# A change to a kernel

A Trainium2 kernel in Tile for eight cores. Each change is traced through the code before it is run; then its result is given, and at the end why.

## The inputs

From the reference program:

~~~python
kernel_name = 'mk_xattn_ffn_d1_seqx_r4_ca4cc9'
~~~

The reference program's inputs, by name, type and shape, before any split over the cores:

~~~text
x: bfloat16 [2, 512, 256]
ctx_1024: bfloat16 [2, 1024, 256]
L0_xattn_W_Q: bfloat16 [256, 256]
L0_xattn_b_Q: bfloat16 [256]
L0_xattn_W_K: bfloat16 [256, 256]
L0_xattn_b_K: bfloat16 [256]
L0_xattn_W_V: bfloat16 [256, 256]
L0_xattn_b_V: bfloat16 [256]
L0_xattn_W_O: bfloat16 [256, 256]
L0_xattn_b_O: bfloat16 [256]
L0_ffn_router_w: bfloat16 [8, 256]
L0_ffn_router_bias: bfloat16 [8]
L0_ffn_sw1: bfloat16 [256, 512]
L0_ffn_sw3: bfloat16 [256, 512]
L0_ffn_sw2: bfloat16 [512, 256]
L0_ffn_ew1: bfloat16 [8, 256, 256]
L0_ffn_ew2: bfloat16 [8, 256, 256]
~~~

## The kernel

This version passes the check below.

~~~python
import numpy as np
from concourse import bass, mybir
from concourse.libnrt import PhysicalAddress, get_dma_mask_from_physical, logical_to_physical_core_id
BF = mybir.dt.bfloat16
FH = mybir.dt.float16
F32 = mybir.dt.float32
I32 = mybir.dt.int32
ACT = mybir.ActivationFunctionType
ALU = mybir.AluOpType
AX = mybir.AxisListType
ET = mybir.EngineType
P = 128
Q2 = P // 2
H = 16
DK = 16
DV = DK + 1
D = 256
FK = 2 * D
FV = 2 * H * DV
GROUPS = [list(range(8))]
BOUND_SQ = (4.0 * 60.0) ** 2
def input_shard_spec():
    return {
        "x": ("core_a", ("core_b", "hbm"), None),
        "ctx_1024": ("core_a", ("core_b", "hbm"), None),
    }
def arm_phys(arm, r):
    base = arm.logical - arm.logical % 8
    phys = logical_to_physical_core_id(base + r, arm.node_id_4)
    return PhysicalAddress.from_phys(phys, node_id=arm.node_id_4)
def kernel(tc, ins, outs):
    nc = tc.nc
    out = outs[0]
    x = ins["x"][0]
    ctx = ins["ctx_1024"][0]
    W = {k: ins["L0_xattn_W_" + k] for k in "QKVO"}
    bias = {k: ins["L0_xattn_b_" + k] for k in "QKVO"}
    rw, rb = ins["L0_ffn_router_w"], ins["L0_ffn_router_bias"]
    sw1, sw3, sw2 = ins["L0_ffn_sw1"], ins["L0_ffn_sw3"], ins["L0_ffn_sw2"]
    ew1, ew2 = ins["L0_ffn_ew1"], ins["L0_ffn_ew2"]
    with (
        tc.sbuf_pool(name="sb", bufs=1) as sb,
        tc.sbuf_pool(name="wk", bufs=2) as wk,
        tc.psum_pool(name="pss", bufs=2) as pss,
        tc.psum_pool(name="psw", bufs=3) as psw,
        tc.psum_pool(name="psa", bufs=1) as psa,
    ):
        gath = [sb.tile([P, 3, D], BF, name="gath0"), sb.tile([P, 4, D], BF, name="gath1")]
        final = sb.tile([P, D], BF, name="final")
        ko = sb.tile([P, FK], BF, name="ko")
        vo = sb.tile([P, FV], BF, name="vo")
        kp = sb.tile([P, 3, FK], BF, name="kp")
        vp = sb.tile([P, 3, FV], BF, name="vp")
        body(tc, nc, sb, wk, pss, psw, psa, gath, final, ko, vo, kp, vp, x, ctx, W, bias,
             rw, rb, sw1, sw3, sw2, ew1, ew2)
        nc.sync.dma_start(out[0, 0:P, :], final[:])
        nc.scalar.dma_start(out[0, P:4 * P, :].rearrange("(r p) d -> p r d", p=P), gath[0][:])
        nc.sync.dma_start(out[1].rearrange("(r p) d -> p r d", p=P), gath[1][:])
def body(tc, nc, sb, wk, pss, psw, psa, gath, final, ko, vo, kp, vp, x, ctx, W, bias,
         rw, rb, sw1, sw3, sw2, ew1, ew2):
    order = tc.manual_schedule(engines={ET.PE, ET.Activation, ET.DVE, ET.Pool})
    with order:
        x_sb = sb.tile([P, D], BF, name="x_sb")
        ctxn = sb.tile([P, 2, D], BF, name="ctxn")
        wn = {k: sb.tile([P, 2, D], BF, name="wn" + k) for k in "QKVO"}
        def wload(eng, k):
            eng.dma_start(wn[k][:], W[k].rearrange("(n p) d -> p n d", p=P))
        bq = sb.tile([P, 2], BF, name="bq")
        bk = sb.tile([P, 2], BF, name="bk")
        nc.sync.dma_start(x_sb[:], x[:, :])
        wload(nc.scalar, "Q")
        nc.sync.dma_start(ctxn[:], ctx.rearrange("(n p) d -> p n d", p=P))
        wload(nc.scalar, "K")
        with nc.allow_non_contiguous_dma(reason="small bias columns"):
            nc.sync.dma_start(bk[:], bias["K"].rearrange("(c p) -> p c", p=P))
            nc.sync.dma_start(bq[:], bias["Q"].rearrange("(c p) -> p c", p=P))
        wload(nc.sync, "V")
        nc.scalar.preload_act_table_set("natural_log_exp_and_others")
        scr = sb.tile([P, P], BF, name="scr")
        nc.vector.memset(scr[:], 0.0)
        eps = sb.tile([P, 1], F32, name="eps")
        nc.vector.memset(eps[:], 1e-5)
        ident = sb.tile([P, P], BF, name="ident")
        nc.gpsimd.memset(ident[:], 1.0)
        nc.gpsimd.affine_select(ident[:], ident[:], pattern=[[1, P]], compare_op=ALU.is_equal,
                                fill=0.0, base=0, channel_multiplier=-1)
        hm = sb.tile([P, 8], BF, name="hm")
        nc.gpsimd.memset(hm[:], 1.0)
        nc.gpsimd.affine_select(hm[:], hm[:], pattern=[[-DK, 8]], compare_op=ALU.is_ge,
                                fill=0.0, base=0, channel_multiplier=1)
        nc.gpsimd.affine_select(hm[:], hm[:], pattern=[[DK, 8]], compare_op=ALU.is_ge,
                                fill=0.0, base=DK - 1, channel_multiplier=-1)
        hmf = sb.tile([P, 8, P], BF, name="hmf")
        nc.vector.tensor_copy(hmf[:], hm[:].unsqueeze(2).to_broadcast([P, 8, P]))
        idh = sb.tile([P, P], FH, name="idh")
        nc.gpsimd.tensor_copy(idh[:], ident[:])
        kvo_v = vo[:].rearrange("p (k h d) -> p k h d", k=2, h=H)
        nc.gpsimd.memset(kvo_v[:, :, :, DK:DV], 1.0)
        kv_cc = tc.collective(replica_groups=GROUPS, shared_outs=[kp[:], vp[:]], sems=6)
        cc = kv_cc.__enter__()
        bo_b = sb.tile([P, D], BF, name="bo_b")
        bv_b = sb.tile([P, D], BF, name="bv_b")
        nc.gpsimd.dma_start(bv_b[:], bias["V"].rearrange("(o d) -> o d", o=1).to_broadcast([P, D]))
        nc.gpsimd.dma_start(bo_b[:], bias["O"].rearrange("(o d) -> o d", o=1).to_broadcast([P, D]))
        rwn = sb.tile([8, D], BF, name="rwn")
        nc.gpsimd.dma_start(rwn[:], rw[:, :])
        rb_b = sb.tile([P, 8], BF, name="rb_b")
        nc.gpsimd.dma_start(rb_b[:], rb.rearrange("(o d) -> o d", o=1).to_broadcast([P, 8]))
        sw1_sb = sb.tile([P, 2, 512], BF, name="sw1_sb")
        sw3_sb = sb.tile([P, 2, 512], BF, name="sw3_sb")
        sw2_sb = sb.tile([P, 4, D], BF, name="sw2_sb")
        ew1_sb = sb.tile([P, 8, 2, D], BF, name="ew1_sb")
        ew2_sb = sb.tile([P, 8, 2, D], BF, name="ew2_sb")
        wload(nc.sync, "O")
        nc.sync.dma_start(sw1_sb[:], sw1.rearrange("(k p) h -> p k h", p=P))
        nc.sync.dma_start(sw3_sb[:], sw3.rearrange("(k p) h -> p k h", p=P))
        def transposes(dst, src, idt):
            nc.tensor.transpose(dst, src, idt)
        def dummy(n):
            ps = pss.tile([P, 4, P], F32, name="ps_d", tag="s")
            for _ in range(n):
                nc.tensor.matmul(ps[:], lhsT=scr[:], rhs=scr[:].unsqueeze(1).to_broadcast([P, 4, P]),
                                 start=True, stop=True)
        wT = {k: sb.tile([P, 2, D], BF, name="wT" + k) for k in "QKV"}
        def wtrans(k):
            ps = pss.tile([P, 2, D], BF, name="ps_wv", tag="s") if k == "V" else psw.tile([P, 2, D], BF, name="ps_wt", tag="w")
            for oc in range(2):
                for ic in range(2):
                    nc.tensor.transpose(ps[:, ic, oc * P:(oc + 1) * P], wn[k][:, oc, ic * P:(ic + 1) * P], ident[:])
            return ps
        dummy(6)
        st = sb.tile([P, 6], F32, name="st")
        mv = sb.tile([P, 2], F32, name="mv")
        rs = sb.tile([P, 1], F32, name="rs")
        nc.vector.bn_stats(st[:], x_sb[:])
        nc.vector.bn_aggr(mv[:], st[:])
        nc.scalar.activation(rs[:], mv[:, 1:2], ACT.Ln, bias=eps[:], scale=1.0)
        nc.scalar.activation(rs[:], rs[:], ACT.Exp, bias=0.0, scale=-0.5)
        nc.scalar.copy(wT["Q"][:], wtrans("Q")[:])
        xn = sb.tile([P, D], FH, name="xn")
        nc.vector.tensor_scalar(xn[:], x_sb[:], mv[:, 0:1], rs[:], op0=ALU.subtract, op1=ALU.mult)
        psc = psw.tile([P, 2, D], BF, name="ps_ct", tag="w")
        for ic in range(2):
            for j in range(2):
                nc.tensor.transpose(psc[:, ic, j * P:(j + 1) * P], ctxn[:, j, ic * P:(ic + 1) * P], ident[:])
        ctxT = sb.tile([P, 2, D], BF, name="ctxT")
        nc.vector.tensor_copy(ctxT[:], psc[:])
        psx = psw.tile([P, 2, P], FH, name="ps_xt", tag="w")
        for ic in range(2):
            nc.tensor.transpose(psx[:, ic, :], xn[:, ic * P:(ic + 1) * P], idh[:])
        xnT = sb.tile([P, 2, P], FH, name="xnT")
        nc.scalar.copy(xnT[:], psx[:])
        nc.vector.tensor_copy(wT["K"][:], wtrans("K")[:])
        def kproj(oc, k0, k1):
            ps = psw.tile([P, k1 - k0], F32, name="ps_k", tag="w")
            for ic in range(2):
                nc.tensor.matmul(ps[:], lhsT=wT["K"][:, ic, oc * P:(oc + 1) * P],
                                 rhs=ctxT[:, ic, k0:k1], start=ic == 0, stop=ic == 1)
            if oc == 0:
                nc.scalar.activation(ko[:, k0:k1], ps[:], ACT.Identity, bias=bk[:, 0:1], scale=1.0)
            else:
                nc.vector.tensor_scalar(ko[:, D:2 * D], ps[:], bk[:, 1:2], None, op0=ALU.add)
        qT = sb.tile([P, 2, P], BF, name="qT")
        psq = psw.tile([P, 2, P], F32, name="ps_q", tag="w")
        for oc in range(2):
            for ic in range(2):
                nc.tensor.matmul(psq[:, oc, :], lhsT=wT["Q"][:, ic, oc * P:(oc + 1) * P],
                                 rhs=xnT[:, ic, :], start=ic == 0, stop=ic == 1)
            nc.scalar.activation(qT[:, oc, :], psq[:, oc, :], ACT.Identity, bias=bq[:, oc:oc + 1], scale=1.0)
            if oc == 0:
                kproj(0, 0, P)
        qbd = sb.tile([P, 2, 2, 8, Q2], BF, name="qbd")
        def qblock(oc, a):
            qs = slice(a * Q2, a * Q2 + Q2)
            nc.vector.tensor_tensor(qbd[:, oc, a], qT[:, oc:oc + 1, qs].to_broadcast([P, 8, Q2]),
                                    hmf[:, :, qs], op=ALU.mult)
        kproj(0, P, D)
        psv_t = wtrans("V")
        qblock(0, 0)
        qblock(0, 1)
        nc.vector.tensor_copy(wT["V"][:], psv_t[:])
        qblock(1, 0)
        qblock(1, 1)
        def kslot(s):
            return ko[:] if s == 0 else kp[:, s - 1, :]
        def vslot(s):
            return (vo[:] if s == 0 else vp[:, s - 1, :]).rearrange("p (k h d) -> p k h d", k=2, h=H)
        def tile_of(s, kb, c):
            return [(c, 0), (c, 1)] if s == 0 else [(0, c), (1, c)]
        def scores(s, kb, c, split=None):
            big = pss.tile([P, 2, 8, Q2], F32, name="ps_s", tag="s")
            units = tile_of(s, kb, c)
            def kt(oc, rows):
                return kslot(s)[rows, oc * D + kb * P:oc * D + (kb + 1) * P]
            if split:
                halves = [split[0].tile([P, 8, Q2], F32, name="ps_4", tag=split[1])[:], big[:, 1]]
                pts = []
                for (oc, a), half in zip(units, halves):
                    nc.tensor.matmul(half, lhsT=kt(oc, slice(0, P)), rhs=qbd[:, oc, a], start=True, stop=True)
                for half in halves:
                    pts.append(wk.tile([P, 8, Q2], BF, name="pt4", bufs=4)[:])
                    nc.scalar.activation(pts[-1], half, ACT.Exp, bias=0.0, scale=0.25)
                return [[pt[:, 2 * j:2 * j + 2, :] for j in range(4)] for pt in pts]
            big = big[:].rearrange("p r (u h) q -> p r u h q", u=2)
            for oc, a in units:
                for r in range(2):
                    rows, hs = slice(r * 64, r * 64 + 64), slice(r * 4, r * 4 + 4)
                    u = a if s == 0 else oc
                    nc.tensor.matmul(big[:, r, u], lhsT=kt(oc, rows), rhs=qbd[rows, oc, a, hs, :], start=True, stop=True)
            pt = wk.tile([P, 2, 2, 4, Q2], BF, name="pt8", bufs=4)
            nc.scalar.activation(pt[:], big, ACT.Exp, bias=0.0, scale=0.25)
            return [[pt[:, j // 2, u, 2 * (j % 2):2 * (j % 2) + 2, :] for j in range(4)] for u in range(2)]
        def pv(s, kb, c, pts):
            vv = vslot(s)
            for (oc, a), pt in zip(tile_of(s, kb, c), pts):
                for j in range(4):
                    h = oc * 8 + 2 * j
                    nc.tensor.matmul(av[a][:, h // 2, :, :], lhsT=pt[j], rhs=vv[:, kb, h:h + 2, :],
                                     start=s == 0 and kb == 0 and h == 0, stop=s == 3 and kb == 1, skip_group_check=True)
        pend = [(0, 0, 0, scores(0, 0, 0, (psa, "a")))]
        av = [psw.tile([P, 8, 2, DV], F32, name="av0", tag="w"), psa.tile([P, 8, 2, DV], F32, name="av1", tag="a")]
        kproj(1, 0, D)
        pend.append((0, 1, 0, scores(0, 1, 0)))
        psv = psw.tile([P, 2, D], F32, name="ps_v", tag="w")
        for j in range(2):
            for ic in range(2):
                nc.tensor.matmul(psv[:, j, :], lhsT=ctxT[:, ic, j * P:(j + 1) * P],
                                 rhs=wT["V"][:, ic, :], start=ic == 0, stop=ic == 1)
        nc.vector.tensor_tensor(kvo_v[:, :, :, 0:DK], psv[:].rearrange("p j (h d) -> p j h d", h=H),
                                bv_b[:].rearrange("p (o h d) -> p o h d", o=1, h=H).to_broadcast([P, 2, H, DK]), op=ALU.add)
        xb = sb.tile([P, D], F32, name="xb")
        xbc = sb.tile([P, D], F32, name="xbc")
        xh = sb.tile([P, D], BF, name="xh")
        xl = sb.tile([P, D], BF, name="xl")
        stb = sb.tile([P, 6], F32, name="stb")
        mvb = sb.tile([P, 2], F32, name="mvb")
        cmat = sb.tile([P, 2, D], BF, name="cmat")
        woc = sb.tile([P, 2, D], FH, name="woc")
        woT = sb.tile([P, 2, D], BF, name="woT")
        rwT = sb.tile([P, 2, 8], BF, name="rwT")
        rbt = sb.tile([P, 8], F32, name="rbt")
        iota8 = sb.tile([P, 8], F32, name="iota8")
        onesv = sb.tile([P, P], BF, name="onesv")
        ones1 = sb.tile([P, P], BF, name="ones1")
        def prep_pool():
            nc.gpsimd.memset(cmat[:], -1.0 / D)
            for c in range(2):
                nc.gpsimd.affine_select(cmat[:, c, :], cmat[:, c, :], pattern=[[1, D]], compare_op=ALU.not_equal,
                                        fill=1.0 - 1.0 / D, base=-c * P, channel_multiplier=-1)
            nc.gpsimd.memset(onesv[:], 1.0 / D)
            nc.gpsimd.memset(ones1[:], 1.0)
            nc.gpsimd.iota(iota8[:], pattern=[[1, 8]], base=0, channel_multiplier=0,
                           allow_small_or_imprecise_dtypes=True)
        prep_pool()
        for arm in tc.SwitchCoreId([ET.Pool], n=512):
            rank = arm.logical % 8
            grp = rank - rank % 4
            for i, (own, peer) in enumerate(((ko, kp), (vo, vp))):
                for d in range(1, 4):
                    dst = arm_phys(arm, grp + (rank + d) % 4)
                    mask = get_dma_mask_from_physical(arm.pa.phys, dst.phys)
                    cc.remote_dma(peer[:, d - 1, :], own[:], remote_sem=cc.sems[3 * i + d - 1],
                                  pid=dst.pnc, routing_id=dst.rid, dma_engine_mask=mask)
            for i, peer in enumerate((kp, vp)):
                for s in range(3):
                    src = arm_phys(arm, grp + (rank - s - 1) % 4)
                    m = get_dma_mask_from_physical(src.phys, arm.pa.phys)
                    cc.wait_inc(cc.sems[3 * i + s], bin(m).count("1"), acquire=[peer[:, s, :]])
        kv_cc.__exit__(None, None, None)
        for g in gath:
            nc.gpsimd.memset(g[:], 0.0)
        with tc.collective(replica_groups=GROUPS, shared_outs=[g[:] for g in gath], sems=2, stream="gather") as cc:
            nc.sync.dma_start(sw2_sb[:], sw2.rearrange("(k p) h -> p k h", p=P))
            nc.gpsimd.tensor_tensor(xb[:], x_sb[:], bo_b[:], op=ALU.add)
            for s in range(3):
                nc.gpsimd.tensor_copy(ew1_sb[0:1, 0, 0, s:s + 1], vp[0:1, s, 0:1])
            nc.gpsimd.tensor_copy(ew2_sb[0:1, 0, 0, 0:1], vp[0:1, 2, 0:1])
            for t, src in ((ew1_sb, ew1), (ew2_sb, ew2)):
                nc.sync.dma_start(t[:].rearrange("p e k h -> p (e k) h"), src.rearrange("e (k p) h -> p (e k) h", p=P))
            def prep_a():
                nc.vector.bn_stats(stb[:], xb[:])
                nc.vector.bn_aggr(mvb[:], stb[:])
                nc.gpsimd.tensor_scalar(xbc[:], xb[:], mvb[:, 0:1], None, op0=ALU.subtract)
                nc.gpsimd.tensor_copy(xh[:], xbc[:])
                nc.gpsimd.tensor_tensor(xl[:], xbc[:], xh[:], op=ALU.subtract)
            pieces = {}
            wo_p = sb.tile([P, 2, 2, P], BF, name="wo_p")
            def prep_w():
                for par in range(2):
                    nc.vector.tensor_copy(wo_p[:, :, par, :].rearrange("p o (j i) -> p o j i", i=DK),
                                          wn["O"][:].rearrange("p o (j a i) -> p o j a i", a=2, i=DK)[:, :, :, par, :])
            def prep_b(jc, oc):
                if oc == 0:
                    pieces["wo"] = psw.tile([P, D], F32, name="ps_wo", tag="w")
                ps = pieces["wo"]
                nc.tensor.matmul(ps[:], lhsT=wo_p[:, oc, jc, :], rhs=cmat[:, oc, :],
                                 start=oc == 0, stop=oc == 1)
                if oc == 1:
                    nc.vector.tensor_copy(woc[:, jc, :], ps[:])
            def prep_c():
                ps = psw.tile([P, 2, 8], BF, name="ps_rw", tag="w")
                for c in range(2):
                    nc.tensor.transpose(ps[:, c, :], rwn[:, c * P:(c + 1) * P], ident[0:8, 0:8])
                nc.vector.tensor_scalar(rwT[:], ps[:], -1.0, None, op0=ALU.mult)
                nc.vector.scalar_tensor_tensor(rbt[:], iota8[:], -(2.0 ** -22), rb_b[:], op0=ALU.mult, op1=ALU.add)
            def prep_d(oc):
                if oc == 0:
                    pieces["wt"] = psw.tile([P, 2, D], BF, name="ps_wt", tag="w")
                ps = pieces["wt"]
                for jc in range(2):
                    nc.tensor.transpose(ps[:, jc, oc * P:(oc + 1) * P], wo_p[:, oc, jc, :], ident[:])
                if oc == 1:
                    nc.vector.tensor_copy(woT[:], ps[:])
            blk = sb.tile([P, P], BF, name="blk")
            kmx = sb.tile([P, 2, 5], F32, name="kmx")
            sqs = {}
            def norm_sq(s):
                w = P if s == 4 else D
                sq = wk.tile([P, 2, D], BF, name="sqn", bufs=2)
                sh = wk.tile([P, 2, P], BF, name="sqh", bufs=2)
                sqs[s] = so = wk.tile([P, 2, P // 2], BF, name="sqo", bufs=5)
                if s == 4:
                    nc.vector.tensor_copy(blk[:].rearrange("p (h i) -> p h i", h=8), hmf[:, :, 0:DK])
                    kk = qT[:]
                else:
                    kk = kslot(s).rearrange("p (a b) -> p a b", a=2)
                nc.vector.tensor_tensor(sq[:, :, 0:w], kk, kk, op=ALU.mult)
                if s == 4:
                    nc.vector.tensor_tensor(so[:], sq[:, :, 0:w // 2], sq[:, :, w // 2:w], op=ALU.max)
                else:
                    nc.vector.tensor_tensor(sh[:], sq[:, :, 0:w // 2], sq[:, :, w // 2:w], op=ALU.max)
                    nc.vector.tensor_tensor(so[:], sh[:, :, 0:w // 4], sh[:, :, w // 4:w // 2], op=ALU.max)
            def norm_max(s):
                ps = psw.tile([P, 2, P // 2], F32, name="ps_n", tag="w")
                nc.tensor.matmul(ps[:], lhsT=blk[:], rhs=sqs[s][:], start=True, stop=True)
                nc.vector.reduce_max(kmx[:, :, s], ps[:], axis=AX.X)
            okc = sb.tile([P, 2], BF, name="okc")
            oki = sb.tile([P, 1], I32, name="oki")
            km = sb.tile([P, 2], F32, name="km")
            nok = [None]
            def flag_a():
                nc.vector.reduce_max(km[:], kmx[:, :, 0:4], axis=AX.X)
                nc.vector.tensor_tensor(km[:], km[:], kmx[:, :, 4], op=ALU.mult)
                nc.vector.tensor_scalar(okc[:], km[:], BOUND_SQ, None, op0=ALU.is_le)
            def flag_b():
                ps = psw.tile([P, 1], F32, name="ps_f", tag="w")
                for c in range(2):
                    nc.tensor.matmul(ps[:], lhsT=ones1[:], rhs=okc[:, c:c + 1], start=c == 0, stop=c == 1)
                nc.vector.tensor_copy(oki[:], ps[:])
            def flag_c():
                _, (v,) = nc.values_load_multi_w_load_instructions(
                    oki[0:1, 0:1], engines=[ET.PE, ET.Activation, ET.DVE, ET.Pool, ET.SP], min_val=0, max_val=2 * P)
                nok[0] = v
            rec = [sb.tile([P, 8], F32, name=f"rec{a}") for a in range(2)]
            attn = [sb.tile([P, 8, DK], FH, name=f"attn{a}") for a in range(2)]
            attnT = [sb.tile([P, 2, Q2], FH, name=f"attnT{a}") for a in range(2)]
            def norm_a(a):
                nc.vector.reciprocal(rec[a][:], av[a][:, :, 0, DK])
                for par in range(2):
                    r = slice(par * Q2, par * Q2 + Q2)
                    nc.vector.tensor_tensor(attn[a][r], av[a][r, :, par, 0:DK],
                                            rec[a][r].unsqueeze(2).to_broadcast([Q2, 8, DK]), op=ALU.mult)
            def norm_b(a):
                ps = psw.tile([P, 2, Q2], FH, name="ps_at", tag="w")
                nc.tensor.transpose(ps[:].rearrange("p a q -> p (a q)"), attn[a][:].rearrange("p j d -> p (j d)"), idh[:])
                nc.vector.tensor_copy(attnT[a][:], ps[:])
            xcT = [sb.tile([P, 2, Q2], FH, name=f"xcT{a}") for a in range(2)]
            sq2 = [sb.tile([P, 2, Q2], BF, name=f"sq2{a}") for a in range(2)]
            xfT = [sb.tile([P, 2, Q2], FH, name=f"xfT{a}") for a in range(2)]
            rstd0 = sb.tile([P, Q2], F32, name="rstd0")
            def resid(a, xc=None):
                if xc is None:
                    xc = psw.tile([P, 2, Q2], F32, name="ps_xc", tag="w")[:]
                for part in range(2):
                    for dc in range(2):
                        nc.tensor.matmul(xc[:, dc, :], lhsT=(xh, xl)[part][:, dc * P:(dc + 1) * P],
                                         rhs=ident[:, a * Q2:(a + 1) * Q2],
                                         start=part == 0 and dc == 0, stop=False, skip_group_check=True)
                return xc
            def oproj(a, xc):
                for par in range(2):
                    for dc in range(2):
                        nc.tensor.matmul(xc[:, dc, :], lhsT=woc[:, par, dc * P:(dc + 1) * P], rhs=attnT[a][:, par, :],
                                         start=False, stop=par == 1, skip_group_check=True)
            def var_row(a, var):
                for dc in range(2):
                    nc.tensor.matmul(var, lhsT=onesv[:], rhs=sq2[a][:, dc, :], start=dc == 0, stop=dc == 1)
            def first_a(xc=None):
                pieces["xc0"] = resid(0, xc)
            def first_b():
                oproj(0, pieces["xc0"])
                nc.vector.tensor_copy(xcT[0][:], pieces["xc0"])
                nc.vector.tensor_tensor(sq2[0][:], xcT[0][:], xcT[0][:], op=ALU.mult)
            def first_c(var=None):
                if var is None:
                    var = psw.tile([P, Q2], F32, name="ps_var0", tag="w")[:]
                pieces["var0"] = var
                var_row(0, var)
            def first_d():
                nc.scalar.activation(rstd0[:], pieces["var0"], ACT.Ln, bias=eps[:], scale=1.0)
                nc.scalar.activation(rstd0[:], rstd0[:], ACT.Exp, bias=0.0, scale=-0.5)
            def first_e():
                nc.vector.tensor_tensor(xfT[0][:], xcT[0][:], rstd0[:].unsqueeze(1).to_broadcast([P, 2, Q2]), op=ALU.mult)
            seq = [(0, 0, 1), (0, 1, 1)]
            seq += [(s, kb, 0) for s in (1, 2, 3) for kb in range(2)]
            seq += [(s, kb, 1) for s in (1, 2, 3) for kb in range(2)]
            extra = {0: [(prep_w,), (norm_sq, 4)], 1: [(prep_b, 0, 0), (norm_sq, 0)], 2: [(prep_b, 0, 1)],
                     3: [(prep_b, 1, 0), (norm_sq, 1)], 4: [(prep_b, 1, 1), (norm_sq, 2)], 5: [(prep_d, 0), (norm_sq, 3)],
                     6: [(prep_d, 1)], 7: [(norm_max, 4), (prep_a,)], 8: [(norm_max, 0)], 9: [(norm_max, 1)],
                     10: [(norm_a, 0), (norm_max, 2), (norm_max, 3)], 11: [(norm_b, 0), (flag_a,), (first_a,)],
                     12: [(first_b,), (flag_b,)], 13: [(flag_c,), (first_c,), (prep_c,)]}
            for i, (s, kb, c) in enumerate(seq):
                pend.append((s, kb, c, scores(s, kb, c, (psw, "w") if i == len(seq) - 1 else None)))
                for f, *args in extra.get(i, ()):
                    f(*args)
                while len(pend) > (3 if i < 4 else 2):
                    pv(*pend.pop(0))
            first_d()
            xc = resid(1)
            while pend:
                pv(*pend.pop(0))
            norm_a(1)
            dummy(2)
            first_e()
            norm_b(1)
            x1 = sb.tile([P, D], F32, name="x1")
            pr = psa.tile([P, D], F32, name="ps_res", tag="a")
            def res(a):
                for par in range(2):
                    nc.tensor.matmul(pr[a * Q2:(a + 1) * Q2, :], lhsT=attnT[a][:, par, :], rhs=woT[:, par, :],
                                     start=par == 0, stop=par == 1)
            res(0)
            if True:
                with tc.If(nok[0] < 2 * P):
                    attn_s = sb.tile([P, H, DK], FH, name="attn_s")
                    tiles = slow_tiles(sb, pss, psw)
                    for oc in range(2):
                        with tc.For_i(0, 8) as h:
                            slow_head(nc, tiles, qbd, kslot, vslot, ident, attn_s, oc, h)
                    for par in range(2):
                        nc.vector.tensor_copy(tiles["perm"][:], attn_s[:].rearrange("p (j a) i -> p a j i", a=2)[:, par])
                        nc.tensor.transpose(tiles["tr"][:, par, :], tiles["perm"][:].rearrange("p j i -> p (j i)"), idh[:])
                        for a in range(2):
                            nc.vector.tensor_copy(attnT[a][:, par, :], tiles["tr"][:, par, a * Q2:(a + 1) * Q2])
                    first_a(tiles["s"][:, 0, 0:P].rearrange("p (c q) -> p c q", c=2))
                    first_b()
                    first_c(tiles["s"][:, 2, 0:Q2])
                    first_d()
                    first_e()
                    res(0)
            oproj(1, xc)
            res(1)
            nc.scalar.activation(sq2[1][:], xc, ACT.Square)
            nc.vector.tensor_copy(xcT[1][:], xc)
            nc.vector.tensor_tensor(x1[:], pr[:], xb[:], op=ALU.add)
            ps13 = pss.tile([P, 2, 4, P], F32, name="ps_13", tag="s")
            ph0 = pss.tile([P, 2, 4, P], F32, name="ps_h0", tag="s")
            def shared_up(pst, wsb, src, a):
                for m in range(4):
                    for c in range(2):
                        nc.tensor.matmul(pst[:, m, a * Q2:(a + 1) * Q2], lhsT=wsb[:, c, m * P:(m + 1) * P],
                                         rhs=src[a][:, c, :], start=c == 0, stop=c == 1)
            def up(e0, ph, a):
                for e in range(2):
                    for m in range(2):
                        for c in range(2):
                            nc.tensor.matmul(ph[:, 2 * e + m, a * Q2:(a + 1) * Q2],
                                             lhsT=ew1_sb[:, e0 + e, c, m * P:(m + 1) * P],
                                             rhs=xfT[a][:, c, :], start=c == 0, stop=c == 1)
            shared_up(ps13[:, 1], sw3_sb, xcT, 0)
            shared_up(ps13[:, 0], sw1_sb, xfT, 0)
            var = psw.tile([P, Q2 + 1], F32, name="ps_var", tag="w")
            var_row(1, var[:, 0:Q2])
            for a in range(2):
                for dc in range(2):
                    nc.tensor.matmul(var[a * Q2:(a + 1) * Q2, Q2:Q2 + 1], lhsT=sq2[a][:, dc, :], rhs=onesv[:, 0:1],
                                     start=dc == 0, stop=dc == 1)
            psr = psw.tile([P, 8], F32, name="ps_r", tag="w")
            for a in range(2):
                for c in range(2):
                    nc.tensor.matmul(psr[a * Q2:(a + 1) * Q2, :], lhsT=xcT[a][:, c, :], rhs=rwT[:, c, :],
                                     start=c == 0, stop=c == 1)
            rstd = sb.tile([P, Q2 + 1], F32, name="rstd")
            nc.scalar.activation(rstd[:], var[:], ACT.Ln, bias=eps[:], scale=1.0)
            nc.scalar.activation(rstd[:], rstd[:], ACT.Exp, bias=0.0, scale=-0.5)
            rcol = rstd[:, Q2:Q2 + 1]
            el = sb.tile([P, 8], F32, name="el")
            nc.scalar.activation(el[:], psr[:], ACT.Exp, bias=0.0, scale=rcol)
            nc.scalar.preload_act_table_set("gelu_and_others")
            up(0, ph0[:, 0], 0)
            up(2, ph0[:, 1], 0)
            shared_up(ps13[:, 1], sw3_sb, xcT, 1)
            nc.vector.tensor_tensor(xfT[1][:], xc, rstd[:, 0:Q2].unsqueeze(1).to_broadcast([P, 2, Q2]), op=ALU.mult)
            hts = []
            def gelu(ph):
                ht = wk.tile([P, 2, 2, P], BF, name="ht", bufs=4)
                nc.scalar.activation(ht[:].rearrange("p e m q -> p (e m) q"), ph, ACT.Gelu, bias=0.0, scale=1.0)
                hts.append(ht)
            cbb = sb.tile([P, 8, P], BF, name="cbb")
            comb = sb.tile([P, 8], BF, name="comb")
            def combs(g):
                pool, tag = ((psw, "w"), (psa, "a"))[g]
                pcb = pool.tile([P, 4, P], F32, name="ps_cb", tag=tag)[:]
                for e in range(4):
                    nc.tensor.matmul(pcb[:, e, :], lhsT=comb[:, g * 4 + e:g * 4 + e + 1].to_broadcast([P, P]),
                                     rhs=ident[:], start=True, stop=True)
                nc.scalar.copy(cbb[:, 4 * g:4 * g + 4, :], pcb)
            shared_up(ps13[:, 0], sw1_sb, xfT, 1)
            ths = sb.tile([P, 4, P], F32, name="ths")
            den, tiny = router(nc, sb, el, rbt, comb)
            nc.scalar.activation(ths[:], ps13[:, 0], ACT.Tanh, bias=0.0, scale=0.5)
            up(0, ph0[:, 0], 1)
            up(2, ph0[:, 1], 1)
            phs = [psw.tile([P, 4, P], F32, name=f"ps_h{e0}", tag="w")[:] for e0 in (4, 6)]
            def up_late(i):
                for a in range(2):
                    up(4 + 2 * i, phs[i], a)
            up_late(0)
            gelu(ph0[:, 0])
            combs(0)
            gelu(ph0[:, 1])
            hsh = sb.tile([P, 4, P], BF, name="hsh")
            def swish_a(i):
                ms = slice(2 * i, 2 * i + 2)
                nc.vector.scalar_tensor_tensor(ths[:, ms], ths[:, ms], 1.0, ps13[:, 0, ms], op0=ALU.add, op1=ALU.mult)
            def swish_b(i):
                ms = slice(2 * i, 2 * i + 2)
                nc.vector.scalar_tensor_tensor(hsh[:, ms], ths[:, ms], 0.5, ps13[:, 1, ms], op0=ALU.mult, op1=ALU.mult)
                for m in range(2 * i, 2 * i + 2):
                    nc.tensor.matmul(psh[:], lhsT=hsh[:, m, :], rhs=sw2_sb[:, m, :], start=m == 0, stop=m == 3)
            swish_a(0)
            swish_a(1)
            up_late(1)
            combs(1)
            gelu(phs[0])
            gelu(phs[1])
            rec2, gate_ops = gate_factor(nc, sb, den, tiny)
            psh = pss.tile([P, D], F32, name="ps_sh", tag="s")
            fin = pss.tile([P, D], F32, name="fin", tag="s")
            acc = sb.tile([P, D], F32, name="acc")
            for g in range(4):
                if g < 2:
                    swish_b(g)
                hc = wk.tile([P, 2, 2, P], BF, name="hc", bufs=4)
                nc.vector.tensor_tensor(hc[:], hts[g][:],
                                        cbb[:, 2 * g:2 * g + 2, :].unsqueeze(2).to_broadcast([P, 2, 2, P]), op=ALU.mult)
                if g < 3:
                    gate_ops[g]()
                else:
                    nc.vector.scalar_tensor_tensor(acc[:], psh[:], rcol, x1[:], op0=ALU.mult, op1=ALU.add)
                for e in range(2):
                    for m in range(2):
                        nc.tensor.matmul(fin[:], lhsT=hc[:, e, m, :], rhs=ew2_sb[:, 2 * g + e, m, :],
                                         start=g == 0 and e == 0 and m == 0, stop=g == 3 and e == 1 and m == 1)
            nc.vector.scalar_tensor_tensor(final[:], fin[:], rec2[:], acc[:], op0=ALU.mult, op1=ALU.add)
            for arm in tc.SwitchCoreId([ET.Pool], n=512):
                rank, dst = arm.logical % 8, arm_phys(arm, 0)
                if rank:
                    g = rank // 4
                    mask = get_dma_mask_from_physical(arm.pa.phys, dst.phys)
                    cc.remote_dma(gath[g][:, rank - 4 if g else rank - 1, :], final[:], remote_sem=cc.sems[g],
                                  pid=dst.pnc, routing_id=dst.rid, dma_engine_mask=mask)
                else:
                    cc.wait_entry_barrier(synchronizes=[])
                    for g, ranks in enumerate((range(1, 4), range(4, 8))):
                        tot = 0
                        for r in ranks:
                            m = get_dma_mask_from_physical(arm_phys(arm, r).phys, dst.phys)
                            tot += bin(m).count("1")
                        cc.wait_inc(cc.sems[g], tot, acquire=[gath[g][:]])
def router(nc, sb, el, rbt, comb):
    s = sb.tile([P, 8], F32, name="r_s")
    sel = sb.tile([P, 8], F32, name="r_sel")
    m8 = sb.tile([P, 8], F32, name="r_m8")
    sm = sb.tile([P, 8], F32, name="r_sm")
    den = sb.tile([P, 1], F32, name="r_den")
    tiny = sb.tile([P, 1], F32, name="r_tiny")
    nc.vector.tensor_scalar(s[:], el[:], 1.0, None, op0=ALU.add)
    nc.vector.reciprocal(s[:], s[:])
    nc.vector.tensor_tensor(sel[:], s[:], rbt[:], op=ALU.add)
    nc.vector.max(m8[:], sel[:])
    nc.vector.scalar_tensor_tensor(sm[:], sel[:], m8[:, 1:2], s[:], op0=ALU.is_ge, op1=ALU.mult, accum_out=den[:])
    nc.vector.tensor_scalar(sel[:], sel[:], m8[:, 1:2], None, op0=ALU.is_ge)
    nc.vector.tensor_scalar(tiny[:], den[:], 1e-9, None, op0=ALU.is_le)
    nc.vector.scalar_tensor_tensor(comb[:], sel[:], tiny[:], sm[:], op0=ALU.mult, op1=ALU.max)
    return den, tiny
def gate_factor(nc, sb, den, tiny):
    rec = sb.tile([P, 1], F32, name="r_rec")
    return rec, (
        lambda: nc.vector.tensor_scalar(den[:], den[:], 1e-9, None, op0=ALU.add),
        lambda: nc.vector.scalar_tensor_tensor(rec[:], tiny[:], 2.0, den[:], op0=ALU.mult, op1=ALU.max),
        lambda: nc.vector.reciprocal(rec[:], rec[:]),
    )
def slow_tiles(sb, pss, psw):
    return {
        "s": pss.tile([P, 4, D], F32, name="sl_s", tag="s"),
        "av": pss.tile([P, DV], F32, name="sl_av", tag="s"),
        "pT": psw.tile([P, 8, P], BF, name="sl_pTp", tag="w"),
        "tr": psw.tile([P, 2, P], FH, name="sl_tr", tag="w"),
        "mx": sb.tile([P, 1], F32, name="sl_mx"),
        "rc": sb.tile([P, 1], F32, name="sl_rc"),
        "q": sb.tile([P, 2, Q2], BF, name="sl_q"),
        "perm": sb.tile([P, 8, DK], FH, name="sl_perm"),
        "p": sb.tile([P, 8, P], BF, name="sl_p"),
        "pTs": sb.tile([P, 8, P], BF, name="sl_pT"),
    }
def slow_head(nc, t, qbd, kslot, vslot, ident, attn_s, oc, h):
    ps, pa, mx, rc, pe, pT = t["s"], t["av"], t["mx"], t["rc"], t["p"], t["pTs"]
    for a in range(2):
        nc.vector.tensor_copy(t["q"][:, a:a + 1, :], qbd[:, oc, a, bass.ds(h, 1), :])
    qh = t["q"][:].rearrange("p a q -> p (a q)")
    for s in range(4):
        nc.tensor.matmul(ps[:, s, :], lhsT=qh, rhs=kslot(s)[:, oc * D:(oc + 1) * D], start=True, stop=True)
    nc.vector.reduce_max(mx[:], ps[:].rearrange("p s k -> p (s k)"), axis=AX.X)
    nc.vector.tensor_scalar(mx[:], mx[:], -0.25, None, op0=ALU.mult)
    nc.scalar.activation(pe[:].rearrange("p b k -> p (b k)"), ps[:].rearrange("p s k -> p (s k)"), ACT.Exp,
                         bias=mx[:], scale=0.25)
    for b in range(8):
        nc.tensor.transpose(t["pT"][:, b, :], pe[:, b, :], ident[:])
    nc.vector.tensor_copy(pT[:], t["pT"][:])
    for b in range(8):
        s, kb = divmod(b, 2)
        v = vslot(s)[:, kb, oc * 8:(oc + 1) * 8, :]
        nc.tensor.matmul(pa[:], lhsT=pT[:, b, :], rhs=v[:, bass.ds(h, 1), :].rearrange("p a d -> p (a d)"),
                         start=b == 0, stop=b == 7)
    nc.vector.reciprocal(rc[:], pa[:, DK:DV])
    nc.vector.tensor_scalar(attn_s[:, oc * 8:(oc + 1) * 8, :][:, bass.ds(h, 1), :].rearrange("p a d -> p (a d)"),
                            pa[:, 0:DK], rc[:], None, op0=ALU.mult)
~~~

## The check

Each version is built for the chip and then run in the instruction-level simulator with its race detector on. The run must end, and the outputs must be finite and agree with the reference within bounds. A version can fail by a data race, a semaphore race, a deadlock, NaN or inf, wrong values, a read of memory that it has not written, or a refusal by the build. The simulator fills memory that was never written with NaN and refuses most reads of bytes that still belong to an earlier tile. Tile gives a tile its slot at its first write; tiles of one tag take their slots in the order in which the code first writes them, while other ready work may be reordered; a deadlock over slots is found when the kernel is built. The race detector takes semaphore waits and drains, with what follows from them, as order. Queue order serves between TensorE's matmuls and transposes, except in the row-tile case below; on another engine it does not order a compute instruction's write after an earlier compute instruction's read, whatever the distance. It also counts as data races, when nothing orders them, two engines on one PSUM bank and 32-partition quadrant, reads included; two matmuls from different row tiles of one tiling mode into one bank and quadrant; and two Pool instructions in which different Q7 cores both read or both write the same 16 partitions, the cores being counted from each operand's start partition. A wait on an engine's compute instruction covers its earlier compute instructions. Most reads of SBUF or PSUM bytes last written under another tensor's name are refused, padding included.

## Change 1, to the kernel above

~~~diff
--- before.py
+++ after.py
@@ -419,16 +419,25 @@
             xc = resid(1)
             while pend:
                 pv(*pend.pop(0))
-            norm_a(1)
-            dummy(2)
-            first_e()
-            norm_b(1)
+            var = psw.tile([P, Q2 + 1 + 8], F32, name="ps_var", tag="w")
             x1 = sb.tile([P, D], F32, name="x1")
             pr = psa.tile([P, D], F32, name="ps_res", tag="a")
             def res(a):
                 for par in range(2):
                     nc.tensor.matmul(pr[a * Q2:(a + 1) * Q2, :], lhsT=attnT[a][:, par, :], rhs=woT[:, par, :],
                                      start=par == 0, stop=par == 1)
+            def per_token(a):
+                rows = slice(a * Q2, (a + 1) * Q2)
+                for dc in range(2):
+                    nc.tensor.matmul(var[rows, Q2:Q2 + 1], lhsT=sq2[a][:, dc, :], rhs=onesv[:, 0:1],
+                                     start=dc == 0, stop=dc == 1)
+                for dc in range(2):
+                    nc.tensor.matmul(var[rows, Q2 + 1:], lhsT=xcT[a][:, dc, :], rhs=rwT[:, dc, :],
+                                     start=dc == 0, stop=dc == 1)
+            norm_a(1)
+            per_token(0)
+            first_e()
+            norm_b(1)
             res(0)
             if True:
                 with tc.If(nok[0] < 2 * P):
@@ -447,6 +456,7 @@
                     first_c(tiles["s"][:, 2, 0:Q2])
                     first_d()
                     first_e()
+                    per_token(0)
                     res(0)
             oproj(1, xc)
             res(1)
@@ -468,24 +478,15 @@
                                              lhsT=ew1_sb[:, e0 + e, c, m * P:(m + 1) * P],
                                              rhs=xfT[a][:, c, :], start=c == 0, stop=c == 1)
             shared_up(ps13[:, 1], sw3_sb, xcT, 0)
+            var_row(1, var[:, 0:Q2])
+            per_token(1)
             shared_up(ps13[:, 0], sw1_sb, xfT, 0)
-            var = psw.tile([P, Q2 + 1], F32, name="ps_var", tag="w")
-            var_row(1, var[:, 0:Q2])
-            for a in range(2):
-                for dc in range(2):
-                    nc.tensor.matmul(var[a * Q2:(a + 1) * Q2, Q2:Q2 + 1], lhsT=sq2[a][:, dc, :], rhs=onesv[:, 0:1],
-                                     start=dc == 0, stop=dc == 1)
-            psr = psw.tile([P, 8], F32, name="ps_r", tag="w")
-            for a in range(2):
-                for c in range(2):
-                    nc.tensor.matmul(psr[a * Q2:(a + 1) * Q2, :], lhsT=xcT[a][:, c, :], rhs=rwT[:, c, :],
-                                     start=c == 0, stop=c == 1)
             rstd = sb.tile([P, Q2 + 1], F32, name="rstd")
-            nc.scalar.activation(rstd[:], var[:], ACT.Ln, bias=eps[:], scale=1.0)
+            nc.scalar.activation(rstd[:], var[:, 0:Q2 + 1], ACT.Ln, bias=eps[:], scale=1.0)
             nc.scalar.activation(rstd[:], rstd[:], ACT.Exp, bias=0.0, scale=-0.5)
             rcol = rstd[:, Q2:Q2 + 1]
             el = sb.tile([P, 8], F32, name="el")
-            nc.scalar.activation(el[:], psr[:], ACT.Exp, bias=0.0, scale=rcol)
+            nc.scalar.activation(el[:], var[:, Q2 + 1:], ACT.Exp, bias=0.0, scale=rcol)
             nc.scalar.preload_act_table_set("gelu_and_others")
             up(0, ph0[:, 0], 0)
             up(2, ph0[:, 1], 0)
@@ -592,11 +593,12 @@
         lambda: nc.vector.reciprocal(rec[:], rec[:]),
     )
 def slow_tiles(sb, pss, psw):
+    pT = psw.tile([P, 8, P], BF, name="sl_pTp", tag="w")
     return {
         "s": pss.tile([P, 4, D], F32, name="sl_s", tag="s"),
         "av": pss.tile([P, DV], F32, name="sl_av", tag="s"),
-        "pT": psw.tile([P, 8, P], BF, name="sl_pTp", tag="w"),
-        "tr": psw.tile([P, 2, P], FH, name="sl_tr", tag="w"),
+        "pT": pT,
+        "tr": pT[:, 0:2, :].bitcast(FH),
         "mx": sb.tile([P, 1], F32, name="sl_mx"),
         "rc": sb.tile([P, 1], F32, name="sl_rc"),
         "q": sb.tile([P, 2, Q2], BF, name="sl_q"),
~~~

### Trace

**Step 1, the hunks in order.**
- Hunk 1: `dummy(2)` goes, which used one tile of `pss` tag "s". `var` becomes a `[P, 73]` F32 tile of `psw` tag "w", made before `norm_a(1)`. `x1`, `pr` and `res` move above `norm_a(1)`. `per_token(a)` is defined, and `per_token(0)` runs between `norm_a(1)` and `first_e()`.
- Hunk 2: `per_token(0)` runs again inside the `tc.If`, after `first_e()`.
- Hunk 3: `var_row(1, ...)` and `per_token(1)` run between the two `shared_up` calls for half 0. `psr` goes. ACT reads `var[:, 0:Q2 + 1]` and `var[:, Q2 + 1:]`.
- Hunk 4: `sl_tr` goes; `"tr"` becomes `pT[:, 0:2, :].bitcast(FH)`.

**Step 2, slots of tag "w" up to the new tile.** The tag has three slots. At i = 13 the last scores write `ps_4`, then `first_c` writes `ps_var0`, then `prep_c` writes `ps_rw`. Next come `xc` from `resid(1)`, the new `var`, and `ps_at` from `norm_b(1)`. Could PE wait for ever on a slot for `var`? `ps_4` is released by the Exp in `scores`, `ps_var0` by the Ln of `first_d()`, and `ps_rw` by the DVE write of `rwT`. All three readers stand before `per_token(0)` in program order, and none needs a later PE instruction. So `xc`, `var` and `ps_at` each receive one of those slots.

**Step 3, slots inside and after the If.** On entry `xc` is live, since `oproj(1, xc)` follows, and `var` is live. `ps_at` ends with the DVE copy to `attnT[1]`, which is before the If. The slow path therefore has one free "w" slot. It formerly first-wrote both `sl_pTp` and `sl_tr`; with `var` held, a second tile would have found no slot. The alias leaves a single tile, `pT`, so the count is 3 of 3.

Afterwards the first writes are `ps_h4` in `up_late(0)`, `ps_cb` in `combs(0)`, and `ps_h6` in `up_late(1)`. The free slot serves `ps_h4`. `var` ends at the `el` Exp and `xc` at the DVE product into `xfT[1]`, both before those writes in program order. No cycle over slots appears.

**Step 4, tags "s" and "a".** Without `dummy(2)` there is one tile fewer on "s". `sl_s` and `sl_av` take slots released by the last score Exps, and `ps13` and `ph0` then take those that `sl_s` and `sl_av` release. On "a" there is one slot; does calling `psa.tile` for `pr` before `norm_a(1)` take the slot from `av1`? A slot is given at the first write, which is `res(0)`, still after `norm_a(1)`, the last reader of `av[1]`. The early call does not matter.

**Step 5, producers of the early reads.** `per_token(0)` reads `sq2[0]` and `xcT[0]`, both written by `first_b` at i = 12; `rwT`, written by `prep_c` at i = 13; and `onesv`, from `prep_pool`. All precede it, and Tile puts a wait on each. `per_token(1)` reads `sq2[1]`, from the ACT Square, and `xcT[1]`, from the DVE copy; both lines stand before `shared_up(ps13[:, 1], sw3_sb, xcT, 0)`. No operand is read before its write.

**Step 6, written-bits in the shared bank.** `var` occupies 292 bytes of one bank. `per_token(0)`, `a` = 0: rows 0..63, column 64, dc 0 with start, dc 1 adding; then columns 65..72, dc 0 with start, dc 1 adding. Could the second start spoil the first group? The first group ends at dc 1 before the second begins, and the Trainium skill's PSUM page says `first_mm` clears bits over the bank and the written quadrants, not data. The sums in column 64 stay.

`var_row(1, var[:, 0:Q2])` then has M = 128: dc 0 clears the bits of all four quadrants and overwrites columns 0..63, and dc 1 adds there. Columns 64..72 of rows 0..63 keep their data, and nothing adds to them again outside a fresh start. `per_token(1)` does rows 64..127 in the same way, again with closed groups. No two groups are open at once.

**Step 7, coverage of the reads.** Ln reads rows 0..127, columns 0..64: columns 0..63 come from `var_row(1)`, and column 64 comes from the two `per_token` calls. Exp reads columns 65..72, filled by both calls. 65 + 8 = 73 matches the tile. The offset, 260 bytes, is a multiple of four, as an F32 operand needs. `rstd` stays `[P, 65]`, matching the Ln input.

**Step 8, bank conflicts and row tiles.** Does another engine touch `var`'s bank while PE writes it? The only readers are the two ACT instructions, after `per_token(1)`, and PE never writes `var` afterwards. All writes contract over 128 partitions, so no different row tiles meet; rows 0..63 and 64..127 are column positions and different quadrants. PE writes are in order. The slot's earlier tile was read by ACT or DVE, and its release orders the first PE write after that read.

**Step 9, the slow path's values.** When the If is taken, `first_b` rewrites `xcT[0]` and `sq2[0]`, so the early column 64 and the router sums are stale. Hunk 2's `per_token(0)` rewrites rows 0..63 with start, after those writes. The earlier PE reads of the two SBUF tiles against the DVE rewrites are ordinary tracked dependencies. `rstd0` and `xfT[0]` are redone as before. Both branches leave correct contents.

**Step 10, the alias.** `pT` is `[P, 8, P]` BF, and its first two blocks viewed as FH have 2-byte elements of the same layout, `[P, 2, P]`. `tiles["tr"][:, par, :]` is thus 128 FH elements, the dtype of `perm` and `idh`, unit step and even count; the 2-byte transpose places each at its own address. Is data still wanted in `pT` overwritten? Its last use is `nc.vector.tensor_copy(pT[:], t["pT"][:])` inside the loop, before the transposes into `tr`. For par = 1, PE writes the bank that DVE read for par = 0; this is one tensor, whose same-bank accesses Tile serializes. Reads and writes stay under one tensor's name. That the view is tracked as that tile rests on `bitcast`, whose body is not printed.

**Step 11, order of products and scaling.** The `el` scale is `rcol`, column 64 of `rstd`, written by the preceding Exp on ACT, a dependency that existed already. `rcol` covers all 128 rows. The arithmetic of each sum is unchanged; only its place moved. The removed `dummy(2)` wrote nothing that is read.

**Step 12, weighing.** No fault survived. The riskiest new access is the long-lived `var` bank, partly filled before the If and cleared of bits by `var_row(1)` later; the start flags on closed groups in `per_token` settle its values, and `"tr": pT[:, 0:2, :].bitcast(FH)` settles the slot count. The remaining doubt is the bitcast view inside the If. The forecast is that the version passes.

Verdict before the run: it passes the check (chance of passing: 86 in 100).

### Result

The version passed the check.

## Why change 1 passed

A near version deadlocked:

~~~text
concourse.bass_interp.DeadlockException: Deadlock detected!
Tile sl_pTp_6833 (needed by I-6829, BassTileConditionalBlock from kernel.py::443) is waiting for a slot of tag 'w' of pool 'psw' (bufs=3); only 2 of that tag's slots are held (by ps_var_6813, ps_xc_6792), but this control-flow block can't start until as many are free as its body uses.
If the tiles on a line above must be live at the same time, raise bufs= for their tag or give some of them another tag.
Core 0, ins I-6950, InstMatmult from kernel.py::383 deadlocked waiting for instruction I-6924, InstTensorCopy from kernel.py::453 to complete in instruction I-6950
[cut]
~~~

From that version to this one:

~~~diff
--- before.py
+++ after.py
@@ -594,9 +594,10 @@
     )
 def slow_tiles(sb, pss, psw):
+    pT = psw.tile([P, 8, P], BF, name="sl_pTp", tag="w")
     return {
         "s": pss.tile([P, 4, D], F32, name="sl_s", tag="s"),
         "av": pss.tile([P, DV], F32, name="sl_av", tag="s"),
-        "pT": psw.tile([P, 8, P], BF, name="sl_pTp", tag="w"),
-        "tr": psw.tile([P, 2, P], FH, name="sl_tr", tag="w"),
+        "pT": pT,
+        "tr": pT[:, 0:2, :].bitcast(FH),
         "mx": sb.tile([P, 1], F32, name="sl_mx"),
         "rc": sb.tile([P, 1], F32, name="sl_rc"),
~~~

The risky place is the slow path's demand on `psw` tag "w", which has `bufs=3`. At the `tc.If` two tiles are still live: `xc`, added to later by `oproj(1, xc)`, and now `var`, which `per_token(0)` has begun before the If and `per_token(1)` finishes after it. One slot remains for the body.

The near version kept `sl_pTp` and `sl_tr` as two tiles of tag "w". Its message names exactly this: `ps_var_6813` and `ps_xc_6792` hold two slots, and the block "can't start until as many are free as its body uses". The body first wrote two and only one could come free; the holders end only after the If, so the build found a deadlock.

The lines that prevent it are `pT = psw.tile([P, 8, P], BF, name="sl_pTp", tag="w")` with `"tr": pT[:, 0:2, :].bitcast(FH)`: the body then needs one slot, 2 + 1 = 3. The alias is harmless because `t["pT"]` is last read by `nc.vector.tensor_copy(pT[:], t["pT"][:])` in the head loops, before `tr` is written. In the original kernel `var` was first written after the If, so `xc` alone held a slot and two tiles fitted. The slot rule for a control-flow block comes from the message.

On a chip. No chip run of this version is shown, and a pass in the simulator leaves that open.

The trace in hindsight. Step 3 decided it: it counted `xc` and `var` live, one free slot, and said a second tile "would have found no slot", which the near version's message confirms.



The pass shows that the build accepts the `bitcast` view of steps 10 and 12. Whether the simulated runs took the slow path is not shown, so neither the view at run time nor the values of step 9 there are shown to have been tested. Step 10 rested on `bitcast`, whose body is not printed.

To carry over. When a PSUM tile is made live across a `tc.If` and a tile held under its tag is not used in the body, as `xc` here, add the slots held across it to the number of other tiles the body uses under the same tag, even if they are used one after another, and compare the sum with `bufs`, even if the body seldom runs.
